# A change to a kernel

A Trainium2 kernel in raw Bass. Each change is traced through the code before it is run; then its result is given, and at the end why.

## The inputs

From the reference program:

~~~python
kernel_name = 'mk_seq_postln_d2_jaxref_r4_341c7e'
~~~

The reference program's inputs, by name, type and shape:

~~~text
L0_attn_x: float32 [4, 512, 512]
L0_attn_qk_w: float32 [512, 512]
L0_attn_vg_w: float32 [1024, 512]
L0_attn_o_w: float32 [512, 512]
L0_attn_a_w: float32 [16, 512]
L0_attn_b_w: float32 [16, 512]
L0_attn_b_bias: float32 [16]
L0_attn_beta_bias: float32 [16]
L0_attn_A_log: float32 [16]
L0_attn_dt_bias: float32 [16]
L0_attn_q_conv_w: float32 [256, 1, 4]
L0_attn_k_conv_w: float32 [256, 1, 4]
L0_attn_v_conv_w: float32 [512, 1, 4]
L0_ffn_gate_weight: float32 [8, 512]
L0_ffn_gate_up_weights: float32 [8, 704, 512]
L0_ffn_down_weights: float32 [8, 512, 352]
L0_ffn_shared_gate_up: float32 [1408, 512]
L0_ffn_shared_down: float32 [512, 704]
L1_attn_in_proj_w: float32 [2048, 512]
L1_attn_conv_w: float32 [1024, 4]
L1_attn_conv_b: float32 [1024]
L1_attn_x_proj_w: float32 [160, 1024]
L1_attn_dt_proj_w: float32 [1024, 128]
L1_attn_dt_proj_b: float32 [1024]
L1_attn_A_log: float32 [1024, 16]
L1_attn_D: float32 [1024]
L1_attn_out_proj_w: float32 [512, 1024]
L1_ffn_W_up: float32 [2048, 512]
L1_ffn_W_gate: float32 [2048, 512]
L1_ffn_W_down: float32 [512, 2048]
~~~

## The kernel

This version passes the check below. Parts that the changes do not touch are left out, as marked.

~~~python
from contextlib import ExitStack
import numpy as np
import concourse.bass as bass
from concourse import mybir
F32 = mybir.dt.float32
F32R = mybir.dt.float32r
U32 = mybir.dt.uint32
ALU = mybir.AluOpType
ACT = mybir.ActivationFunctionType
AX_X = mybir.AxisListType.X
ds = bass.ds
P = 128
B, T, D = 4, 512, 512
KT = D // P
NTOK = B * T
H, DK, DV = 16, 16, 32
CH = 16
NCH = T // CH
HG = 2
TL = HG * B
SCALE = DK ** -0.5
NQKV = 8
NPROJ = 12
E, FE = 8, 352
NC0 = 28
GUW = 2 * D + P
DI, NS, DTR = 1024, 16, 128
NDT = DI // P
F1 = 2048
NC1 = F1 // P
EPS_LN = 1e-5
EPS_L2 = 1e-6
EPS_RMS = float(np.finfo(np.float32).eps)
EPS_T = 1e-8
class Chain:
    def __init__(self, eng, sem, base=0):
        self.eng, self.sem, self.base, self.n = eng, sem, base, 0
    def link(self, ins):
        self.n += 1
        ins.then_inc(self.sem, 1)
        self.eng.wait_ge(self.sem, self.base + self.n)
STAGE = 4
def build(nc, a, out):
    ctx = ExitStack()
    with ctx:
        def sb(name, shape, dt=F32):
            return ctx.enter_context(nc.sbuf_tensor(name, shape, dt))
        def sem(name):
            return ctx.enter_context(nc.semaphore(name))
        def scratch(name, shape):
            return nc.dram_tensor(name, shape, F32).ap()
        nr = [0]
        def rview(at, size, pat=None, **kw):
            nr[0] += 1
            with nc.sbuf_tensor(f"skip{nr[0]}", [P, at], F32), nc.sbuf_tensor(f"r{nr[0]}", [P, size], F32R) as v:
                pass
            v = v[:]
            return v.rearrange(pat, **kw) if pat else v
# ... lines 59 to 62 left out
        hah = rview(44288, 1024, "p (s t) -> p s t", s=2)
        hal = rview(45312, 1024, "p (s t) -> p s t", s=2)
        cbh = rview(8192, 2048, "p (b t) -> p b t", b=B)
        cbl = rview(10240, 2048, "p (b t) -> p b t", b=B)
        xh = rview(17664, 4096, "p (s k t) -> p s k t", s=2, k=KT)
        xl = rview(21760, 4096, "p (s k t) -> p s k t", s=2, k=KT)
        txh = rview(8192, 2048, "p (k t) -> p k t", k=KT)
        txl = rview(10240, 2048, "p (k t) -> p k t", k=KT)
        tah = [rview(12288 + 1024 * i, 512) for i in range(3)] + [rview(16640, 512)]
        tal = [rview(12800 + 1024 * i, 512) for i in range(3)] + [rview(17152, 512)]
        qgu = [rview(17664 + 4096 * i, 4096, "p (c w m) -> p c w m", c=4, w=2) for i in range(4)]
        qdn = [rview(34048 + 4096 * i, 4096, "p (c m) -> p c m", c=8) for i in range(2)]
        ar = sb("arena", [P, 47104])
        def view(at, size, pat=None, **kw):
            v = ar[:, at:at + size]
            return v.rearrange(pat, **kw) if pat else v
        x = view(0, 8192, "p (k t) -> p k t", k=KT)
        KQ = view(0, 8192, "p (s l t) -> p s l t", s=2, l=TL)
        QT = view(8192, 4096, "p (l t) -> p l t", l=TL)
        LT = view(12288, 4096, "p (l t) -> p l t", l=TL)
        LTB = view(16384, 4096, "p (l t) -> p l t", l=TL)
        O = view(12288, 8192, "p (l c v) -> p l c v", l=TL, c=NCH)
        MT = view(20480, 4096, "p (l t) -> p l t", l=TL)
        AT = view(24576, 4096, "p (l t) -> p l t", l=TL)
        xin = view(20480, 8192, "p (k t) -> p k t", k=KT)
        V = view(28672, 8192, "p (l c v) -> p l c v", l=TL, c=NCH)
# ... lines 89 to 91 left out
        EX = 36864
# ... lines 93 to 98 left out
        PM = view(EX, 4096, "p (j l i) -> p j l i", j=CH, l=2 * TL)
        PT = view(EX + 4096, 4096, "p (j l i) -> p j l i", j=CH, l=2 * TL)
        ptmp = view(28672, 3600)
        KX = view(EX, 2048, "p (s l m) -> p s l m", s=2, l=TL)
        QX = view(EX + 2048, 2048, "p (s l m) -> p s l m", s=2, l=TL)
        TX = view(EX + 4096, 2048, "p (s l m) -> p s l m", s=2, l=TL)
        AX_ = view(EX + 6144, 2048, "p (s l m) -> p s l m", s=2, l=TL)
        KDX = view(EX + 8192, 2048, "p (s l m) -> p s l m", s=2, l=TL)
# ... lines 107 to 111 left out
        S = tA[:, 0:512].rearrange("p (s l v) -> p s l v", s=2, l=TL)
        R = tA[:, 512:1024].rearrange("p (s l v) -> p s l v", s=2, l=TL)
# ... lines 114 to 118 left out
        def const(n):
            c0[0] += n
            return cst[:, c0[0] - n:c0[0]]
# ... lines 122 to 135 left out
        malog = const(NDT * NS).rearrange("p (c n) -> p c n", c=NDT)
        epsc = sb("epsc", [P, 4])
        onesd = sb("onesd", [P, P])
        r_ix = sb("r_ix", [P, 4, 8], U32)
        dtb2 = sb("dtb2", [P, NDT])
        negA2 = sb("negA2", [P, NDT * NS])
        tsc = sb("tsc", [P, 16])
        negA = sb("negA", [H, 1])
        bb = sb("bb", [H, 1])
        psum = ctx.enter_context(nc.psum_tensor("psum", [P, 8, 512], F32))
        g_scr = scratch("g_scr", (B, P, 4 * T))
        v_tok = scratch("v_tok", (B, T, H * DV))
        o_tok = scratch("o_tok", (B, T, H * DV))
# ... lines 149 to 154 left out
        osq_ok ostd_ok on_ok o_out ol_in gl_in xl_in ot_mm on2 y_mm x_ok
        ln_mean ln_c ln_c2 ln_sq ln_var ln_std ln_done out_done dvx
        lg_mm rt_d rt_a rt_ok rt_mm cb_ok ci
        f_gu f_du f_g f_u f_c f_s f_up f_cb f_m1 f_act
        xw_in cw_used c_mm c_first c_ok c_sil xp_mm xd_ok bc_out dt_mm dt_ok sp_a sp_d sp_f du_ok out_mm res_ok
        da_ok db_ok sc hc_ok red_mm ys_ok y_ok z_mm z_ok
        f_gh f_gs f_dh f_ds f_hh f_hl xh_ok xl_ok cl_ok tw_in tdw_in th_ok tl_ok ab_ok sum_mm sc_ok tq_ok t_g t_u t_s t_up t_act t_dn pool_steps ach2 dch2 dch3""".split()
        names += [f"f_gin{i}" for i in range(4)] + [f"f_din{i}" for i in range(4)] + ["cw_in0", "cw_in1"] + [f"bc_in{q}" for q in range(2)]
        s = {n: sem(n) for n in names}
        lnsq = tmpA[:]
        lnstd = dec[:, 0:2].rearrange("p a t -> p (a t)")
        lnrs = dec[:, 2:4].rearrange("p a t -> p (a t)")
        ot = view(17664, 2048, "p (t c) -> p t c", t=KT)
# ... lines 168 to 194 left out
        BC = view(34048, 4096, "p (r w n t) -> p r w n t", r=2, w=2, n=2)
        dB = view(38144, 4096, "p (s j t) -> p s j t", s=4, j=2)
        dA = view(42240, 2048, "p (s j t) -> p s j t", s=2, j=2)
        cacc = view(44288, 1024, "p (s t) -> p s t", s=2)
        spu = view(44288, 2048)
        spe = tmpA[:].rearrange("p c t -> p (c t)")
        tgu = view(17664, NC1 * 1024, "p (c w m) -> p c w m", c=NC1, w=2)
        tdn = view(34048, NC1 * D, "p (c m) -> p c m", c=NC1)
        ts = view(42240, 1024, "p (s t) -> p s t", s=2)
        tu = view(43264, 1024, "p (s t) -> p s t", s=2)
        ta = view(44288, 1024, "p (s t) -> p s t", s=2)
        tg = view(8192, 4096)
        bc_scr = scratch("bc_scr", (B, 2 * NS, T))
        def attn_post_sync(sp):
            sp.wait_ge(s["o_out"], 256)
            sp.dma_start(x, a["x"]).then_inc(s["xl_in"], 16)
            sp.dma_start(wo, a["wo"]).then_inc(s["xl_in"], 16)
            for b in range(B):
                if b:
                    sp.wait_ge(s["on2"], 4 * b)
                sp.dma_start(ot, o_tok[b].rearrange("(t p) c -> p t c", p=P)).then_inc(s["ol_in"], 16)
                sp.dma_start(gl.rearrange("p c t -> p (c t)"), g_scr[b]).then_inc(s["ol_in"], 16)
            if STAGE == 1:
                sp.wait_ge(s["ln_done"], B)
                sp.dma_start(out, x).then_inc(s["out_done"], 16)
        def ln_act(act, q):
            square_act(act, q)
            root_act(act, q)
        def square_act(act, q):
            act.wait_ge(s["ln_c"], q + 1)
            nc.scalar.activation(lnsq, x[:, :, (q % B) * T:(q % B + 1) * T], ACT.Square).then_inc(s["ln_sq"], 1)
        def root_act(act, q):
            act.wait_ge(s["ln_var"], q + 1)
            nc.scalar.activation(lnstd, psum[:, 7], ACT.Sqrt, bias=epsc[:, 1:2]).then_inc(s["ln_std"], 1)
        def ln_dve(dve, q):
            center_dve(dve, q)
            scale_dve(dve, q)
        def center_dve(dve, q):
            v = nc.vector
            xb = x[:, :, (q % B) * T:(q % B + 1) * T]
            dve.wait_ge(s["ln_mean"], q + 1)
            v.tensor_tensor(xb, xb, psum[:, 7].unsqueeze(1).broadcast_to([P, KT, T]), ALU.subtract).then_inc(s["ln_c"], 1)
        def scale_dve(dve, q):
            v = nc.vector
            xb = x[:, :, (q % B) * T:(q % B + 1) * T]
            dve.wait_ge(s["ln_std"], q + 1)
            v.reciprocal(lnrs, lnstd).then_inc(s["ln_c2"], 1)
            dve.wait_ge(s["ln_c2"], q + 1)
            v.tensor_tensor(xb, xb, lnrs.unsqueeze(1).broadcast_to([P, KT, T]), ALU.mult).then_inc(s["ln_done"], 1)
        def ln_pe(pe, q):
            mean_pe(pe, q)
            var_pe(pe, q)
        def mean_pe(pe, q):
            mm = nc.tensor.matmul
            pe.wait_ge(s["x_ok"], q + 1)
            xb = x[:, :, (q % B) * T:(q % B + 1) * T]
            for k in range(KT):
                ins = mm(psum[:, 7], onesd[:], xb[:, k], start=(k == 0), stop=(k == KT - 1))
            ins.then_inc(s["ln_mean"], 1)
        def var_pe(pe, q):
            mm = nc.tensor.matmul
            pe.wait_ge(s["ln_sq"], q + 1)
            for k in range(KT):
                ins = mm(psum[:, 7], onesd[:], lnsq[:, k], start=(k == 0), stop=(k == KT - 1))
            ins.then_inc(s["ln_var"], 1)
# ... lines 260 to 272 left out
        OUT_BANK = (7, 4, 7, 6)
        ITS = 2 * NS // 2
        def slot_of(kind, b):
            if kind == "x":
                return 12 * b - 12 if b >= 2 else 4 * b
            if kind == "z":
                return 8 + 12 * b - 4 * (b == B - 1)
            return 16 + 12 * b - 4 * (b == B - 2) - 8 * (b == B - 1)
        def scan_sync(sp):
            sp.wait_ge(s["y_mm"], 2 * B)
            sp.dma_start(xpw, a["xpw"]).then_inc(s["xw_in"], 16)
            sp.dma_start(dtw, a["dtw"]).then_inc(s["xw_in"], 16)
            def load(kind, b, i):
                n = slot_of(kind, b) + i
                sp.wait_ge(s["cw_used"], n + 1)
                src = a["inw"][:, i + 4 * (kind == "z")] if kind != "out" else a["outw"][:, i]
                sp.dma_start(cw[:, n % 2], src).then_inc(s[f"cw_in{n % 2}"], 16)
            def store_bc(b):
                sp.wait_ge(s["xd_ok"], 2 * b + 1)
                sp.dma_start(bc_scr[b], bcs[0:2 * NS]).then_inc(s["bc_out"], 16)
                sp.wait_ge(s["bc_out"], 16 * (b + 1))
            def fill_bc(f):
                if f >= 2:
                    sp.wait_ge(s["hc_ok"], 4 * (f - 1))
                for w in range(2):
                    n0 = w * NS + 2 * (f % 8)
                    sp.dma_start(BC[:, f % 2, w].rearrange("p n t -> p (n t)"),
                                 bc_scr[f // 16, n0:n0 + 2].rearrange("n t -> (n t)").partition_broadcast(P)
                                 ).then_inc(s[f"bc_in{f % 2}"], 16)
# ... lines 302 to 321 left out
            for i in range(4):
                load("out", B - 1, i)
            if STAGE == 3:
                sp.wait_ge(s["ln_done"], 3 * B)
                sp.dma_start(out, x).then_inc(s["out_done"], 16)
        def ternary_sync(sp):
            sp.wait_ge(s["ln_done"], 3 * B)
            sp.dma_start(tgu.rearrange("p c w m -> p (c w m)"), a["gu1"]).then_inc(s["tw_in"], 16)
            sp.dma_start(tdn.rearrange("p c m -> p (c m)"), a["dn1"]).then_inc(s["tdw_in"], 16)
            for b in range(B):
                sp.wait_ge(s["ln_done"], 3 * B + b + 1)
                sp.dma_start(out[:, :, b * T:(b + 1) * T], x[:, :, b * T:(b + 1) * T]).then_inc(s["out_done"], 16)
        def moe_pool(pool):
            pool.wait_ge(s["on_ok"], 1)
            nc.gpsimd.memset(cbh[0:E + 1].bitcast(F32), 1.0).then_inc(s["ci"], 1)
# ... lines 337 to 339 left out
            with pool.Fori(0, B * NC0 // 2) as h:
                for u in range(2):
# ... lines 342 to 346 left out
                    pool.wait_ge(s["f_cb"], n + 2)
                    pool.wait_ge(s["f_hl"], n + 1)
                    nc.gpsimd.tensor_tensor(ha[:, u], hm[:, u], hc[:, u], ALU.mult).then_inc(s["f_act"], 1)
        def scan_pool(pool):
            for b in range(B):
                for it in range(ITS):
# ... lines 353 to 356 left out
                    for q in range(4):
                        k, j = 4 * f + q, 4 * h + 2 * (q % 2)
                        pool.wait_ge(s["red_mm"], k + 1)
                        nc.gpsimd.tensor_tensor(dB[:, q], du[:, j:j + 2],
                                                BC[:, f % 2, 0, q // 2].unsqueeze(1).broadcast_to([P, 2, T]),
                                                ALU.mult).then_inc(s["db_ok"], 1)
        def ternary_pool(pool):
            pool.sem_inc(s["t_act"], 2)
            with pool.Fori(0, B * NC1 // 2) as h:
                for u in range(2):
                    n = 2 * h + u
                    pool.wait_ge(s["t_s"], n + 2)
                    pool.wait_ge(s["t_up"], n + 2)
                    pool.wait_ge(s["tl_ok"], n + 1)
                    nc.gpsimd.tensor_tensor(ta[:, u], ts[:, u], tu[:, u], ALU.mult).then_inc(s["t_act"], 1)
        def route_act(act, b):
            act.wait_ge(s["rt_d"], 2 * b + 1)
            nc.scalar.activation(r_e, r_e, ACT.Exp).then_inc(s["rt_a"], 1)
            if b == 0:
                act.wait_ge(s["ci"], 2)
            act.wait_ge(s["rt_mm"], b + 1)
            nc.scalar.copy(cbh[0:E, b], psum[0:E, 7]).then_inc(s["cb_ok"], 1)
# ... lines 379 to 382 left out
            def evac(n, u):
                act.wait_ge(s["f_m1"], n + 1)
                act.wait_ge(s["f_g"], n + 1)
                nc.scalar.activation(hs[:, u % 2], psum[:, 4], ACT.Silu).then_inc(s["f_s"], 1)
                act.wait_ge(s["f_u"], n + 1)
                nc.scalar.copy(hu[:, u % 2], psum[:, 5]).then_inc(s["f_up"], 1)
                act.wait_ge(s["f_c"], n + 5)
                act.wait_ge(s["f_act"], n + 1)
                nc.scalar.copy(hc[:, u % 2], psum[:, 6]).then_inc(s["f_cb"], 1)
                act.wait_ge(s["f_act"], n + 3)
                act.wait_ge(s["f_du"], n + 3)
                nc.scalar.copy(hah[:, u % 2], ha[:, u % 2]).then_inc(s["f_hh"], 1)
            def round_x(b):
                if b >= 2:
                    act.wait_ge(s["y_mm"], B + b - 1)
                nc.scalar.copy(xh[:, b % 2], x[:, :, b * T:(b + 1) * T]).then_inc(s["xh_ok"], 1)
# ... lines 399 to 411 left out
        def scan_act(act):
# ... lines 413 to 417 left out
            def first_tap(b, c):
                act.wait_ge(s["c_mm"], NDT * b + c + 1)
                if b and c < 2:
                    act.wait_ge(s["sp_f"], 2 * b)
                if c >= 2:
                    act.wait_ge(s["c_sil"], NDT * b + c - 1)
                nc.scalar.activation(cacc[:, c % 2], psum[:, 4 + c % 2], ACT.Identity, scale=mamc[:, c, 3:4],
                                     bias=mamc[:, c, 4:5]).then_inc(s["c_first"], 1)
            def silu(b, c):
                act.wait_ge(s["c_ok"], 2 + NDT * b + c + 1)
                if b >= 2:
                    act.wait_ge(s["z_ok"], NDT * (b - 2) + c + 1)
                nc.scalar.activation(xs[:, b % 2, c], cacc[:, c % 2], ACT.Silu).then_inc(s["c_sil"], 1)
            def bc_out(b):
                act.wait_ge(s["xp_mm"], 2 * b + 1)
                if b:
                    act.wait_ge(s["bc_out"], 16 * b)
                nc.scalar.copy(bcs[0:2 * NS], psum[0:2 * NS, 6]).then_inc(s["xd_ok"], 1)
            def xdt_out(b):
                act.wait_ge(s["xp_mm"], 2 * b + 2)
                nc.scalar.copy(xdt, psum[:, 6]).then_inc(s["xd_ok"], 1)
            def dt_in(b, c0):
                for c in (c0, c0 + 1):
                    act.wait_ge(s["dt_mm"], NDT * b + c + 1)
                    if b >= 2 and c == 0:
                        act.wait_ge(s["y_mm"], 2 * B + b - 1)
                    nc.scalar.activation(dt[:, b % 2, c], psum[:, 4 + c % 2], ACT.Identity, bias=dtb2[:, c:c + 1]).then_inc(s["dt_ok"], 1)
            def exp_half(b, h):
                act.wait_ge(s["dt_ok"], 2 + NDT * b + 4 * h + 4)
                if b or h:
                    act.wait_ge(s["sp_f"], 2 * b + h)
                ch.link(nc.scalar.activation(spe, dt[:, b % 2, 4 * h:4 * h + 4].rearrange("p c t -> p (c t)"), ACT.Abs))
                nc.scalar.activation(spe, spe, ACT.Exp, scale=-1.0).then_inc(s["sp_a"], 1)
            def log_half(b, h):
                act.wait_ge(s["sp_d"], 2 * b + h + 1)
                nc.scalar.activation(spu, spu, ACT.Ln).then_inc(s["sp_a"], 1)
            def decays(b, it, q):
                h, k = it // 8, 4 * (ITS * b + it) + q
                if it % 8 == 0 and q == 0:
                    act.wait_ge(s["sp_f"], 2 * b + h + 1)
                act.wait_ge(s["sc"], 2 * k + 2)
                n = 2 * (it % 8) + q // 2
                for i in range(2):
                    j = 4 * h + 2 * (q % 2) + i
                    ins = nc.scalar.activation(dA[:, q % 2, i], dt[:, b % 2, j], ACT.Exp, scale=negA2[:, j * NS + n:j * NS + n + 1])
                ins.then_inc(s["da_ok"], 1)
            def sums_out(b, h):
                act.wait_ge(s["red_mm"], 4 + 4 * (ITS * b + 8 * h + 8))
                for i in range(4):
                    nc.scalar.copy(dt[:, b % 2, 4 * h + i], psum[:, i]).then_inc(s["ys_ok"], 1)
# ... lines 468 to 511 left out
                        if i == 57:
                            dt_in(nx, 2)
                            exp_half(nx, 0)
                        if i == 62:
                            log_half(nx, 0)
                            dt_in(nx, 4)
            sums_out(B - 1, 1)
            ln_act(act, 3 * B - 2)
            ln_act(act, 3 * B - 1)
        def ternary_act(act):
            act.sem_inc(s["t_s"], 1)
            act.sem_inc(s["t_up"], 1)
            act.wait_ge(s["ln_done"], 3 * B)
            for w in range(2):
                act.wait_ge(s["tw_in"], 16)
                for h in range(2):
                    nc.scalar.activation(tg.rearrange("p (c m) -> p c m", c=8), tgu[:, 8 * h:8 * h + 8, w], ACT.Abs,
                                         accum_out=tsc[:, 2 * w + h:2 * w + h + 1]).then_inc(s["ab_ok"], 1)
                    act.wait_ge(s["ab_ok"], 2 * w + h + 1)
            act.wait_ge(s["tdw_in"], 16)
            for h in range(2):
                nc.scalar.activation(tg.rearrange("p (c m) -> p c m", c=8), tdn[:, 8 * h:8 * h + 8], ACT.Abs,
                                     accum_out=tsc[:, 4 + h:5 + h]).then_inc(s["ab_ok"], 1)
                act.wait_ge(s["ab_ok"], 4 + h + 1)
            act.wait_ge(s["sc_ok"], 1)
            act.wait_ge(s["tq_ok"], 1)
            def evac(n, u):
                act.wait_ge(s["t_act"], n + 1)
                act.wait_ge(s["t_g"], n + 1)
                nc.scalar.activation(ts[:, u % 2], psum[:, 4], ACT.Silu, scale=tsc[:, 9:10]).then_inc(s["t_s"], 1)
                act.wait_ge(s["t_u"], n + 1)
                nc.scalar.activation(tu[:, u % 2], psum[:, 5], ACT.Identity, scale=tsc[:, 10:11]).then_inc(s["t_up"], 1)
                act.wait_ge(s["t_act"], n + 3)
                act.wait_ge(s["t_dn"], n + 1)
                nc.scalar.copy(tah[u], ta[:, u % 2]).then_inc(s["th_ok"], 1)
            for b in range(B):
                act.wait_ge(s["ln_done"], 3 * B)
                if b:
                    act.wait_ge(s["t_u"], NC1 * b)
                nc.scalar.copy(txh, x[:, :, b * T:(b + 1) * T]).then_inc(s["xh_ok"], 1)
                for c in range(4):
                    evac(NC1 * b + c, c)
                    if c == 2 and b:
                        square_act(act, 3 * B + b - 1)
                    if c == 3 and b:
                        root_act(act, 3 * B + b - 1)
                with act.Fori(1, NC1 // 4) as h:
                    for u in range(4):
                        evac(NC1 * b + 4 * h + u, u)
            ln_act(act, 4 * B - 1)
        def route_dve(dve, b, ch):
# ... lines 563 to 565 left out
            for t in range(4):
                ch.link(v.max(r_top[:, t], r_lg[:, t]))
                ch.link(v.max_index(r_ix[:, t], r_top[:, t], r_lg[:, t]))
            v.tensor_tensor(r_e, r_lg, r_top[:, :, 0:1].broadcast_to([P, 4, E]), ALU.subtract).then_inc(s["rt_d"], 1)
            ch.link(v.tensor_copy(r_ixf, r_ix[:]))
            io = iota8.unsqueeze(1).broadcast_to([P, 4, E])
# ... lines 572 to 581 left out
            dve.wait_ge(s["cb_ok"], b + 1)
            v.tensor_tensor(cbl[0:E, b], psum[0:E, 7], cbh[0:E, b].bitcast(F32), ALU.subtract).then_inc(s["cl_ok"], 1)
        def residual_only(dve, q):
            xb = x[:, :, (q % B) * T:(q % B + 1) * T]
            dve.wait_ge(s["y_mm"], q + 1)
            nc.vector.tensor_tensor(xb, xb, psum[:, 0:4], ALU.add).then_inc(s["x_ok"], 1)
        def moe_dve(dve):
            v = nc.vector
            def split_gu(n, u):
                dve.wait_ge(s[f"f_gin{u}"], 16 * n4(n, u))
                dve.wait_ge(s["f_c"], n + 3)
                v.tensor_copy(guh[:, u % 2], gu[:, u]).then_inc(s["f_gh"], 1)
                dve.wait_ge(s["f_gh"], n + 1)
                v.tensor_tensor(gul[:, u % 2], gu[:, u, 0:2 * D], guh[:, u % 2, 0:2 * D].bitcast(F32),
                                ALU.subtract).then_inc(s["f_gs"], 1)
            def split_dn(n, u):
                dve.wait_ge(s[f"f_din{u}"], 16 * n4(n, u))
                dve.wait_ge(s["f_du"], n + 3)
                v.tensor_copy(dnh[:, u % 2], dn[:, u]).then_inc(s["f_dh"], 1)
                dve.wait_ge(s["f_dh"], n + 1)
                v.tensor_tensor(dnl[:, u % 2], dn[:, u], dnh[:, u % 2].bitcast(F32), ALU.subtract).then_inc(s["f_ds"], 1)
            def rest(n, u):
                dve.wait_ge(s["f_hh"], n + 1)
                v.tensor_tensor(hal[:, u % 2], ha[:, u % 2], hah[:, u % 2].bitcast(F32), ALU.subtract).then_inc(s["f_hl"], 1)
            def rest_x(b):
                dve.wait_ge(s["xh_ok"], b + 1)
                v.tensor_tensor(xl[:, b % 2], x[:, :, b * T:(b + 1) * T], xh[:, b % 2].bitcast(F32), ALU.subtract).then_inc(s["xl_ok"], 1)
# ... lines 609 to 611 left out
                def n4(n, u):
                    return grp[0] + 1
# ... lines 614 to 636 left out
        def residual_dve(dve, q):
            xb = x[:, :, (q % B) * T:(q % B + 1) * T]
            dve.wait_ge(s["y_mm"], q + 1)
            nc.vector.tensor_tensor(xb, xb, psum[:, 0:4], ALU.add).then_inc(s["x_ok"], 1)
            dve.wait_ge(s["x_ok"], q + 1)
            ln_dve(dve, q)
        def scan_dve(dve):
# ... lines 644 to 647 left out
            def conv(b, c):
                dve.wait_ge(s["c_first"], NDT * b + c + 1)
                o, ps = cacc[:, c % 2], psum[:, 4 + c % 2]
                for j in (1, 2, 3):
                    ins = v.scalar_tensor_tensor(out=o[:, j:], in0=ps[:, 0:T - j], scalar=mamc[:, c, 3 - j:4 - j],
                                                 in1=o[:, j:], op0=ALU.mult, op1=ALU.add)
                    if j < 3:
                        ch.link(ins)
                ins.then_inc(s["c_ok"], 1)
            def log1p_parts(b, h):
                dve.wait_ge(s["sp_a"], 4 * b + 2 * h + 1)
                ch.link(v.tensor_scalar(spu, spe, 1.0, None, ALU.add))
                v.scalar_tensor_tensor(out=spe, in0=spu, scalar=-1.0, in1=spe, op0=ALU.add, op1=ALU.subtract).then_inc(s["sp_d"], 1)
            def softplus(b, h):
                d = dt[:, b % 2, 4 * h:4 * h + 4].rearrange("p c t -> p (c t)")
                dve.wait_ge(s["sp_d"], 2 * b + h + 1)
                dve.wait_ge(s["sp_a"], 4 * b + 2 * h + 2)
                ch.link(v.tensor_tensor(spu, spu, spe, ALU.subtract))
                v.scalar_tensor_tensor(out=d, in0=d, scalar=0.0, in1=spu, op0=ALU.max, op1=ALU.add).then_inc(s["sp_f"], 1)
            def times_dt(b, h):
                dve.wait_ge(s["sp_f"], 2 * b + h + 1)
                dve.wait_ge(s["c_sil"], NDT * b + 4 * h + 4)
                v.tensor_tensor(du[:, 4 * h:4 * h + 4], dt[:, b % 2, 4 * h:4 * h + 4], xs[:, b % 2, 4 * h:4 * h + 4],
                                ALU.mult).then_inc(s["du_ok"], 1)
            def scan(b, it, q):
                k = 4 * (ITS * b + it) + q
                dve.wait_ge(s["da_ok"], k + 1)
                dve.wait_ge(s["db_ok"], k + 1)
                for i in range(2):
                    v.tensor_tensor_scan(dB[:, q, i], dA[:, q % 2, i], dB[:, q, i], 0.0, ALU.mult, ALU.add).then_inc(s["sc"], 1)
                if k:
                    times_c(k - 1)
            def times_c(k):
                f, q = k // 4, k % 4
                if q == 0:
                    dve.wait_ge(s[f"bc_in{f % 2}"], 32 * (f // 2 + 1))
                dve.wait_ge(s["sc"], 4 + 2 * k + 2)
                v.tensor_tensor(dB[:, q], dB[:, q], BC[:, f % 2, 1, q // 2].unsqueeze(1).broadcast_to([P, 2, T]),
                                ALU.mult).then_inc(s["hc_ok"], 1)
            def gate(b, c):
                xc, yc = xs[:, b % 2, c], dt[:, b % 2, c]
                dve.wait_ge(s["ys_ok"], NDT * b + c + 1)
                v.scalar_tensor_tensor(out=yc, in0=xc, scalar=mamd[:, c:c + 1], in1=yc, op0=ALU.mult,
                                       op1=ALU.add).then_inc(s["y_ok"], 1)
                dve.wait_ge(s["y_ok"], NDT * b + c + 1)
                dve.wait_ge(s["z_mm"], NDT * b + c + 1)
                v.tensor_tensor(yc, yc, psum[:, 4 + c % 2], ALU.mult).then_inc(s["z_ok"], 1)
            def residual_tile(b, m):
                xb = x[:, m, b * T:(b + 1) * T]
                if m < 3:
                    dve.wait_ge(s["out_mm"], 3 * b + m + 1)
                else:
                    dve.wait_ge(s["y_mm"], 2 * B + b + 1)
                v.tensor_tensor(xb, xb, psum[:, OUT_BANK[m]], ALU.add).then_inc(s["res_ok" if m < 3 else "x_ok"], 1)
            for c in range(NDT):
                conv(0, c)
# ... lines 704 to 734 left out
                            softplus(nx, 0)
                        if i == 63:
                            times_dt(nx, 0)
            times_c(4 * ITS * B - 1)
            for c in range(NDT):
                gate(B - 1, c)
            ln_dve(dve, 3 * B - 2)
            for m in range(KT):
                residual_tile(B - 1, m)
            dve.wait_ge(s["x_ok"], 3 * B)
            ln_dve(dve, 3 * B - 1)
        def ternary_dve(dve):
            v = nc.vector
            ch = Chain(dve, s["dch3"])
            dve.wait_ge(s["sum_mm"], 1)
            ch.link(v.tensor_reduce(tsc[:, 6:9], psum[:, 7, 0:6].rearrange("p (w h) -> p w h", h=2), AX_X, ALU.add))
            ch.link(v.tensor_scalar(tsc[:, 6:9], tsc[:, 6:9], D / (F1 * D), EPS_T, ALU.mult, ALU.add))
            ch.link(v.tensor_scalar(tsc[:, 9:12], tsc[:, 6:9], -1.0, None, ALU.mult))
            ch.link(v.tensor_scalar(tsc[:, 12:15], tsc[:, 6:9], 0.5, None, ALU.mult))
            ch.link(v.tensor_scalar(tsc[:, 6:9], tsc[:, 6:9], -0.5, None, ALU.mult))
            dve.sem_inc(s["sc_ok"], 1)
            for w in range(3):
                for h in range(4):
                    m = tgu[:, 4 * h:4 * h + 4, w] if w < 2 else tdn[:, 4 * h:4 * h + 4]
                    q = qgu[h][:, :, w] if w < 2 else qdn[h // 2][:, 4 * (h % 2):4 * (h % 2) + 4]
                    k = tg[:, 0:2048].rearrange("p (c m) -> p c m", c=4)
                    ch.link(v.tensor_scalar(k, m, tsc[:, 12 + w:13 + w], None, ALU.is_gt))
                    ch.link(v.scalar_tensor_tensor(out=q, in0=m, scalar=tsc[:, 6 + w:7 + w], in1=k, op0=ALU.is_lt, op1=ALU.subtract))
            dve.sem_inc(s["tq_ok"], 1)
            def rest(n, u):
                dve.wait_ge(s["th_ok"], n + 1)
                v.tensor_tensor(tal[u], ta[:, u % 2], tah[u].bitcast(F32), ALU.subtract).then_inc(s["tl_ok"], 1)
            def residual(b):
                q = 3 * B + b
                xb = x[:, :, b * T:(b + 1) * T]
                dve.wait_ge(s["y_mm"], q + 1)
                v.scalar_tensor_tensor(out=xb, in0=psum[:, 0:4], scalar=tsc[:, 11:12], in1=xb, op0=ALU.mult,
                                       op1=ALU.add).then_inc(s["x_ok"], 1)
            for b in range(B):
                dve.wait_ge(s["xh_ok"], B + b + 1)
                v.tensor_tensor(txl, x[:, :, b * T:(b + 1) * T], txh.bitcast(F32), ALU.subtract).then_inc(s["xl_ok"], 1)
                if b:
                    residual(b - 1)
                for u in range(4):
                    rest(NC1 * b + u, u)
                    if b and u == 2:
                        center_dve(dve, 3 * B + b - 1)
                if b:
                    scale_dve(dve, 3 * B + b - 1)
                with dve.Fori(1, NC1 // 4) as h:
                    for u in range(4):
                        rest(NC1 * b + 4 * h + u, u)
            residual(B - 1)
            dve.wait_ge(s["x_ok"], 4 * B)
            ln_dve(dve, 4 * B - 1)
        def route_pe(pe, b):
            mm = nc.tensor.matmul
            pe.wait_ge(s["ln_done"], b + 1)
            for t in range(4):
                for k in range(KT):
# ... lines 795 to 801 left out
        def moe_pe(pe):
            mm = nc.tensor.matmul
            R = lambda v: v
            for b in range(B):
                def gate_up(n, u):
                    pe.wait_ge(s["f_gh"], n + 1)
                    for w, done, free in ((0, "f_g", "f_s"), (1, "f_u", "f_up")):
                        pe.wait_ge(s[free], n + 1)
                        if w == 0:
                            pe.wait_ge(s["f_gs"], n + 5)
                        for k in range(KT):
                            c = k * 256 + w * P
# ... lines 814 to 820 left out
                    mm(psum[:, 6], sel, cbh[0:E + 1, b], start=True, stop=False)
                    mm(psum[:, 6], sel, cbl[0:E + 1, b], start=False, stop=True).then_inc(s["f_c"], 1)
                def down(n, u, first=False, last=False):
                    pe.wait_ge(s["f_ds"], n + 5)
                    pe.wait_ge(s["f_hl"], n + 3)
                    for m in range(KT):
                        wh, wl = (v[:, u % 2, m * P:(m + 1) * P] for v in (dnh, dnl))
                        mm(psum[:, m], wh, hah[:, u % 2], start=first, stop=False)
                        mm(psum[:, m], wh, hal[:, u % 2], start=False, stop=False)
                        ins = mm(psum[:, m], wl, hah[:, u % 2], start=False, stop=last)
                    ins.then_inc(s["f_du"], 1)
# ... lines 832 to 854 left out
        def scan_pe(pe):
# ... lines 856 to 889 left out
            def xdt_part(b, h):
                if h == 0:
                    pe.wait_ge(s["xd_ok"], 2 * b + 1)
                for k in range(4 * h, 4 * h + 4):
                    ins = mm(psum[:, 6], xpw[:, k, 0:DTR], xs[:, b % 2, k], start=(k == 0), stop=(k == NDT - 1))
                if h:
                    ins.then_inc(s["xp_mm"], 1)
            def dt_tiles(b, c0):
                pe.wait_ge(s["xd_ok"], 2 * b + 2)
                pe.wait_ge(s["c_ok"], 2 + NDT * (b + 1))
                if b >= 2:
                    pe.wait_ge(s["res_ok"], 3 * (b - 2) + 2)
                for c in (c0, c0 + 1):
                    pe.wait_ge(s["dt_ok"], NDT * b + c + 1)
                    mm(psum[:, 4 + c % 2], dtw[:, c * P:(c + 1) * P], xdt, start=True, stop=True).then_inc(s["dt_mm"], 1)
            def sums(b, it, q):
                h, k = it // 8, 4 * (ITS * b + it) + q
                n = 2 * (it % 8) + q // 2
                if n == 0 and (b or h):
                    pe.wait_ge(s["ys_ok"], 4 * (2 * b + h))
                pe.wait_ge(s["hc_ok"], k + 1)
                for i in range(2):
                    ins = mm(psum[:, 2 * (q % 2) + i], ident, dB[:, q, i], start=(n == 0), stop=(n == NS - 1))
                ins.then_inc(s["red_mm"], 1)
            def z_tile(b, c):
                if c < 2:
                    pe.wait_ge(s["dt_ok"], 2 + NDT * min(b + 2, B))
                else:
                    pe.wait_ge(s["z_ok"], NDT * b + c - 1)
                proj("z", b, c, 4 + c % 2, "z_mm")
            def output(b, m, h):
                n = slot_of("out", b) + m
                if h == 0:
                    pe.wait_ge(s["z_ok"], NDT * (b + 1))
                    pe.wait_ge(s[f"cw_in{n % 2}"], 16 * (n // 2 + 1))
                    if m == 0 and b:
                        pe.wait_ge(s["ln_std"], 2 * B + b)
                    if m == 1 and b + 2 < B:
                        pe.wait_ge(s["c_ok"], 2 + NDT * (b + 3))
                    if m == 2:
                        pe.wait_ge(s["res_ok"], 3 * b + 1)
                    if m == 3:
                        pe.wait_ge(s["xd_ok"], 2 * min(b + 3, B))
                for k in range(4 * h, 4 * h + 4):
                    ins = mm(psum[:, OUT_BANK[m]], cw[:, n % 2, k * P:(k + 1) * P], dt[:, b % 2, k],
                             start=(k == 0), stop=(k == NDT - 1))
                if h:
                    ins.then_inc(s["cw_used"], 1)
                    pe.drain().then_inc(s["out_mm" if m < 3 else "y_mm"], 1)
            for c in range(NDT):
                x_tile(0, c)
# ... lines 941 to 966 left out
                        if i in (44, 46):
                            xdt_part(nx, (i - 44) // 2)
                        if i in (52, 54, 57, 61):
                            dt_tiles(nx, 2 * (52, 54, 57, 61).index(i))
            for c in range(NDT):
                z_tile(B - 1, c)
            ln_pe(pe, 3 * B - 2)
            for m in range(KT):
                for h in range(2):
                    output(B - 1, m, h)
            ln_pe(pe, 3 * B - 1)
        def ternary_pe(pe):
            mm = nc.tensor.matmul
            pe.wait_ge(s["ab_ok"], 6)
            mm(psum[:, 7, 0:6], onesd[:], tsc[:, 0:6], start=True, stop=True).then_inc(s["sum_mm"], 1)
            pe.wait_ge(s["tq_ok"], 1)
            R = lambda v: v
            for b in range(B):
                pe.wait_ge(s["xl_ok"], B + b + 1)
                def down(c):
                    pe.wait_ge(s["tl_ok"], NC1 * b + c + 3)
                    for m in range(KT):
                        w = qdn[c // 8][:, c % 8, m * P:(m + 1) * P]
                        mm(psum[:, m], w, tah[c % 4], start=(c == 0), stop=False)
                        ins = mm(psum[:, m], w, tal[c % 4], start=False, stop=(c == NC1 - 1))
                    ins.then_inc(s["t_dn"], 1)
                for c in range(NC1):
                    n = NC1 * b + c
                    for w, done, free in ((0, "t_g", "t_s"), (1, "t_u", "t_up")):
                        pe.wait_ge(s[free], n + 1)
                        for k in range(KT):
                            wt = qgu[c // 4][:, c % 4, w, k * P:(k + 1) * P]
                            mm(psum[:, 4 + w], wt, txh[:, k], start=(k == 0), stop=False)
                            ins = mm(psum[:, 4 + w], wt, txl[:, k], start=False, stop=(k == KT - 1))
                        ins.then_inc(s[done], 1)
                    if c == 2:
                        pe.wait_ge(s["x_ok"], 3 * B + b)
                    if c >= 2:
                        down(c - 2)
                    if c == 3 and b:
                        mean_pe(pe, 3 * B + b - 1)
                    if c == 4 and b:
                        var_pe(pe, 3 * B + b - 1)
                down(NC1 - 2)
                down(NC1 - 1)
                pe.drain().then_inc(s["y_mm"], 1)
            ln_pe(pe, 4 * B - 1)
        @block.sync
# ... lines 1015 to 1071 left out
            def expand(dst, src, i, done):
                nc.gpsimd.tensor_tensor(dst.rearrange("p l (h j) -> p l h j", h=8),
                                        src[:, :, ds(i * CH, CH)].unsqueeze(2).broadcast_to([P, TL, 8, CH]),
                                        bmask.unsqueeze(1).unsqueeze(3).broadcast_to([P, TL, 8, CH]),
                                        ALU.mult).then_inc(done, 1)
# ... lines 1077 to 1177 left out
            dve.sem_inc(s["f_gs"], 4)
            dve.sem_inc(s["f_ds"], 4)
            dve.sem_inc(s["f_hl"], 2)
            dve.sem_inc(s["tl_ok"], 2)
# ... lines 1182 to 1260 left out
            def expand(dst, src, i, done):
                v.tensor_tensor(dst.rearrange("p l (h j) -> p l h j", h=8),
                                src[:, :, ds(i * CH, CH)].unsqueeze(2).broadcast_to([P, TL, 8, CH]),
                                bmask.unsqueeze(1).unsqueeze(3).broadcast_to([P, TL, 8, CH]), ALU.mult).then_inc(done, 1)
# ... lines 1265 to 1301 left out
                v.tensor_tensor(xb, xb, psum[:, 0:4], ALU.add).then_inc(s["x_ok"], 1)
# ... lines 1303 to 1323 left out
                pe.sem_inc(s["red_mm"], 4)
                pe.sem_inc(s["t_dn"], 4)
# ... lines 1326 to 1328 left out
                def proj(c, bank, done):
                    for k in range(KT):
                        ins = mm(psum[:, bank], wproj[:, c, k], xb[:, k], start=(k == 0), stop=(k == KT - 1))
                    ins.then_inc(done, 1)
# ... lines 1333 to 1432 left out
def kernel(**inp):
# ... lines 1434 to 1437 left out
    def tiles(w):
        r, c = w.shape
        return np.ascontiguousarray(w.reshape(r // P, P, c // P, P).transpose(3, 0, 2, 1))
    def lhs(w):
        return np.ascontiguousarray(w.T.reshape(w.shape[1] // P, P, w.shape[0]).transpose(1, 0, 2))
    def flat(v):
        return v.reshape(P, -1)
# ... lines 1445 to 1468 left out
        np.eye(P, dtype=f), selk, selkT, delta, smask, bmask, dl16, iota8, convw, hp,
# ... lines 1470 to 1489 left out
    def gate_up(gt, upw, n):
        t = np.stack([gt.reshape(n, P, KT, P), upw.reshape(n, P, KT, P)])
        return t.transpose(1, 4, 3, 0, 2)
# ... lines 1493 to 1498 left out
    gu1 = np.stack([wu.reshape(NC1, P, KT, P), wg.reshape(NC1, P, KT, P)]).transpose(4, 1, 0, 3, 2).reshape(P, -1)
    dn1 = np.ascontiguousarray(wd.T).reshape(NC1, P, D).transpose(1, 0, 2).reshape(P, -1)
# ... lines 1501 to 1512 left out
    aps = {n: nc.dram_tensor(f"in_{n}", v.shape, mybir.dt.from_np(v.dtype), kind="ExternalInput").ap()
           for n, v in arrays.items()}
    out = nc.dram_tensor("out_x", (P, KT, NTOK), F32, kind="ExternalOutput").ap()
# ... lines 1516 to 1520 left out
~~~

## The check

Each version is built for the chip and then run in the instruction-level simulator with its race detector on. The run must end, and the outputs must be finite and agree with the reference within bounds. A version can fail by a data race, a semaphore race, a deadlock, NaN or inf, wrong values, a read of memory that it has not written, or a refusal by the build. The simulator fills memory that was never written with NaN and refuses most reads of bytes that still belong to an earlier tile.

## Change 1, to the kernel above

~~~diff
--- before.py
+++ after.py
@@ -66,12 +66,13 @@
         cbl = rview(10240, 2048, "p (b t) -> p b t", b=B)
         xh = rview(17664, 4096, "p (s k t) -> p s k t", s=2, k=KT)
         xl = rview(21760, 4096, "p (s k t) -> p s k t", s=2, k=KT)
-        txh = rview(8192, 2048, "p (k t) -> p k t", k=KT)
-        txl = rview(10240, 2048, "p (k t) -> p k t", k=KT)
-        tah = [rview(12288 + 1024 * i, 512) for i in range(3)] + [rview(16640, 512)]
-        tal = [rview(12800 + 1024 * i, 512) for i in range(3)] + [rview(17152, 512)]
-        qgu = [rview(17664 + 4096 * i, 4096, "p (c w m) -> p c w m", c=4, w=2) for i in range(4)]
-        qdn = [rview(34048 + 4096 * i, 4096, "p (c m) -> p c m", c=8) for i in range(2)]
+        txh = rview(17664, 2048, "p (k t) -> p k t", k=KT)
+        txl = rview(19712, 2048, "p (k t) -> p k t", k=KT)
+        tah = [rview(25856 + 1024 * i, 512) for i in range(4)]
+        tal = [rview(26368 + 1024 * i, 512) for i in range(4)]
+        GU_AT, DN_AT = (13568, 21760, 29952, 34048), (38144, 42240)
+        qgu = [rview(at, 4096, "p (c w m) -> p c w m", c=4, w=2) for at in GU_AT]
+        qdn = [rview(at, 4096, "p (c m) -> p c m", c=8) for at in DN_AT]
         ar = sb("arena", [P, 47104])
         def view(at, size, pat=None, **kw):
             v = ar[:, at:at + size]
@@ -139,7 +140,7 @@
         r_ix = sb("r_ix", [P, 4, 8], U32)
         dtb2 = sb("dtb2", [P, NDT])
         negA2 = sb("negA2", [P, NDT * NS])
-        tsc = sb("tsc", [P, 16])
+        tsc = sb("tsc", [P, 24])
         negA = sb("negA", [H, 1])
         bb = sb("bb", [H, 1])
         psum = ctx.enter_context(nc.psum_tensor("psum", [P, 8, 512], F32))
@@ -158,7 +159,7 @@
         f_gu f_du f_g f_u f_c f_s f_up f_cb f_m1 f_act
         xw_in cw_used c_mm c_first c_ok c_sil xp_mm xd_ok bc_out dt_mm dt_ok sp_a sp_d sp_f du_ok out_mm res_ok
         da_ok db_ok sc hc_ok red_mm ys_ok y_ok z_mm z_ok
-        f_gh f_gs f_dh f_ds f_hh f_hl xh_ok xl_ok cl_ok tw_in tdw_in th_ok tl_ok ab_ok sum_mm sc_ok tq_ok t_g t_u t_s t_up t_act t_dn pool_steps ach2 dch2 dch3""".split()
+        f_gh f_gs f_dh f_ds f_hh f_hl xh_ok xl_ok cl_ok tw_in th_ok tl_ok ab_ok sum_mm sc_ok tq_ok t_g t_u t_s t_up t_act t_dn pool_steps ach2 dch2 dch3""".split()
         names += [f"f_gin{i}" for i in range(4)] + [f"f_din{i}" for i in range(4)] + ["cw_in0", "cw_in1"] + [f"bc_in{q}" for q in range(2)]
         s = {n: sem(n) for n in names}
         lnsq = tmpA[:]
@@ -198,12 +199,12 @@
         cacc = view(44288, 1024, "p (s t) -> p s t", s=2)
         spu = view(44288, 2048)
         spe = tmpA[:].rearrange("p c t -> p (c t)")
-        tgu = view(17664, NC1 * 1024, "p (c w m) -> p c w m", c=NC1, w=2)
-        tdn = view(34048, NC1 * D, "p (c m) -> p c m", c=NC1)
-        ts = view(42240, 1024, "p (s t) -> p s t", s=2)
-        tu = view(43264, 1024, "p (s t) -> p s t", s=2)
-        ta = view(44288, 1024, "p (s t) -> p s t", s=2)
-        tg = view(8192, 4096)
+        tgu = [view(at, 4096, "p (c w m) -> p c w m", c=4, w=2) for at in GU_AT]
+        tdn = [view(at, 4096, "p (c m) -> p c m", c=8) for at in DN_AT]
+        tg = view(8192, 2048, "p (c m) -> p c m", c=4)
+        ts = view(10240, 1024, "p (s t) -> p s t", s=2)
+        tu = view(11264, 1024, "p (s t) -> p s t", s=2)
+        ta = view(12288, 1024, "p (s t) -> p s t", s=2)
         bc_scr = scratch("bc_scr", (B, 2 * NS, T))
         def attn_post_sync(sp):
             sp.wait_ge(s["o_out"], 256)
@@ -325,9 +326,6 @@
                 sp.wait_ge(s["ln_done"], 3 * B)
                 sp.dma_start(out, x).then_inc(s["out_done"], 16)
         def ternary_sync(sp):
-            sp.wait_ge(s["ln_done"], 3 * B)
-            sp.dma_start(tgu.rearrange("p c w m -> p (c w m)"), a["gu1"]).then_inc(s["tw_in"], 16)
-            sp.dma_start(tdn.rearrange("p c m -> p (c m)"), a["dn1"]).then_inc(s["tdw_in"], 16)
             for b in range(B):
                 sp.wait_ge(s["ln_done"], 3 * B + b + 1)
                 sp.dma_start(out[:, :, b * T:(b + 1) * T], x[:, :, b * T:(b + 1) * T]).then_inc(s["out_done"], 16)
@@ -515,37 +513,37 @@
                         if i == 62:
                             log_half(nx, 0)
                             dt_in(nx, 4)
+            act.wait_ge(s["red_mm"], 4 + 4 * ITS * B)
+            for i in range(2):
+                act.dma_start(tdn[i].rearrange("p c m -> p (c m)"), a["dn1"][:, 4096 * i:4096 * i + 4096]).then_inc(s["tw_in"], 16)
+            for i in range(4):
+                act.dma_start(tgu[i].rearrange("p c w m -> p (c w m)"), a["gu1"][:, 4096 * i:4096 * i + 4096]).then_inc(s["tw_in"], 16)
             sums_out(B - 1, 1)
-            ln_act(act, 3 * B - 2)
-            ln_act(act, 3 * B - 1)
+            square_act(act, 3 * B - 2)
+            root_act(act, 3 * B - 2)
         def ternary_act(act):
             act.sem_inc(s["t_s"], 1)
             act.sem_inc(s["t_up"], 1)
-            act.wait_ge(s["ln_done"], 3 * B)
-            for w in range(2):
-                act.wait_ge(s["tw_in"], 16)
-                for h in range(2):
-                    nc.scalar.activation(tg.rearrange("p (c m) -> p c m", c=8), tgu[:, 8 * h:8 * h + 8, w], ACT.Abs,
-                                         accum_out=tsc[:, 2 * w + h:2 * w + h + 1]).then_inc(s["ab_ok"], 1)
-                    act.wait_ge(s["ab_ok"], 2 * w + h + 1)
-            act.wait_ge(s["tdw_in"], 16)
-            for h in range(2):
-                nc.scalar.activation(tg.rearrange("p (c m) -> p c m", c=8), tdn[:, 8 * h:8 * h + 8], ACT.Abs,
-                                     accum_out=tsc[:, 4 + h:5 + h]).then_inc(s["ab_ok"], 1)
-                act.wait_ge(s["ab_ok"], 4 + h + 1)
+            act.wait_ge(s["tw_in"], 16 * 6)
+            for w in range(3):
+                for h in range(4):
+                    m = tgu[h][:, :, w] if w < 2 else tdn[h // 2][:, 4 * (h % 2):4 * (h % 2) + 4]
+                    nc.scalar.activation(tg, m, ACT.Abs, accum_out=tsc[:, 4 * w + h:4 * w + h + 1]).then_inc(s["ab_ok"], 1)
+                    act.wait_ge(s["ab_ok"], 4 * w + h + 1)
+            ln_act(act, 3 * B - 1)
             act.wait_ge(s["sc_ok"], 1)
-            act.wait_ge(s["tq_ok"], 1)
             def evac(n, u):
                 act.wait_ge(s["t_act"], n + 1)
                 act.wait_ge(s["t_g"], n + 1)
-                nc.scalar.activation(ts[:, u % 2], psum[:, 4], ACT.Silu, scale=tsc[:, 9:10]).then_inc(s["t_s"], 1)
+                nc.scalar.activation(ts[:, u % 2], psum[:, 4], ACT.Silu, scale=tsc[:, 15:16]).then_inc(s["t_s"], 1)
                 act.wait_ge(s["t_u"], n + 1)
-                nc.scalar.activation(tu[:, u % 2], psum[:, 5], ACT.Identity, scale=tsc[:, 10:11]).then_inc(s["t_up"], 1)
+                nc.scalar.activation(tu[:, u % 2], psum[:, 5], ACT.Identity, scale=tsc[:, 16:17]).then_inc(s["t_up"], 1)
                 act.wait_ge(s["t_act"], n + 3)
                 act.wait_ge(s["t_dn"], n + 1)
                 nc.scalar.copy(tah[u], ta[:, u % 2]).then_inc(s["th_ok"], 1)
             for b in range(B):
-                act.wait_ge(s["ln_done"], 3 * B)
+                act.wait_ge(s["y_mm"], 3 * B)
+                act.wait_ge(s["ln_done"], 2 * B + b + 1)
                 if b:
                     act.wait_ge(s["t_u"], NC1 * b)
                 nc.scalar.copy(txh, x[:, :, b * T:(b + 1) * T]).then_inc(s["xh_ok"], 1)
@@ -738,29 +736,41 @@
             times_c(4 * ITS * B - 1)
             for c in range(NDT):
                 gate(B - 1, c)
-            ln_dve(dve, 3 * B - 2)
+                if c == 3:
+                    center_dve(dve, 3 * B - 2)
+                if c == 6:
+                    scale_dve(dve, 3 * B - 2)
             for m in range(KT):
                 residual_tile(B - 1, m)
-            dve.wait_ge(s["x_ok"], 3 * B)
-            ln_dve(dve, 3 * B - 1)
         def ternary_dve(dve):
             v = nc.vector
             ch = Chain(dve, s["dch3"])
             dve.wait_ge(s["sum_mm"], 1)
-            ch.link(v.tensor_reduce(tsc[:, 6:9], psum[:, 7, 0:6].rearrange("p (w h) -> p w h", h=2), AX_X, ALU.add))
-            ch.link(v.tensor_scalar(tsc[:, 6:9], tsc[:, 6:9], D / (F1 * D), EPS_T, ALU.mult, ALU.add))
-            ch.link(v.tensor_scalar(tsc[:, 9:12], tsc[:, 6:9], -1.0, None, ALU.mult))
-            ch.link(v.tensor_scalar(tsc[:, 12:15], tsc[:, 6:9], 0.5, None, ALU.mult))
-            ch.link(v.tensor_scalar(tsc[:, 6:9], tsc[:, 6:9], -0.5, None, ALU.mult))
+            mean = tsc[:, 12:15]
+            ch.link(v.tensor_reduce(mean, psum[:, 7, 0:12].rearrange("p (w h) -> p w h", h=4), AX_X, ALU.add))
+            ch.link(v.tensor_scalar(mean, mean, D / (F1 * D), EPS_T, ALU.mult, ALU.add))
+            ch.link(v.tensor_scalar(tsc[:, 15:18], mean, -1.0, None, ALU.mult))
+            ch.link(v.tensor_scalar(tsc[:, 18:21], mean, 0.5, None, ALU.mult))
+            ch.link(v.tensor_scalar(tsc[:, 21:24], mean, -0.5, None, ALU.mult))
             dve.sem_inc(s["sc_ok"], 1)
-            for w in range(3):
-                for h in range(4):
-                    m = tgu[:, 4 * h:4 * h + 4, w] if w < 2 else tdn[:, 4 * h:4 * h + 4]
-                    q = qgu[h][:, :, w] if w < 2 else qdn[h // 2][:, 4 * (h % 2):4 * (h % 2) + 4]
-                    k = tg[:, 0:2048].rearrange("p (c m) -> p c m", c=4)
-                    ch.link(v.tensor_scalar(k, m, tsc[:, 12 + w:13 + w], None, ALU.is_gt))
-                    ch.link(v.scalar_tensor_tensor(out=q, in0=m, scalar=tsc[:, 6 + w:7 + w], in1=k, op0=ALU.is_lt, op1=ALU.subtract))
-            dve.sem_inc(s["tq_ok"], 1)
+            center_dve(dve, 3 * B - 1)
+            def quantise(w, h):
+                m = tgu[h][:, :, w] if w < 2 else tdn[h // 2][:, 4 * (h % 2):4 * (h % 2) + 4]
+                q = qgu[h][:, :, w] if w < 2 else qdn[h // 2][:, 4 * (h % 2):4 * (h % 2) + 4]
+                ch.link(v.tensor_scalar(tg, m, tsc[:, 18 + w:19 + w], None, ALU.is_gt))
+                v.scalar_tensor_tensor(out=q, in0=m, scalar=tsc[:, 21 + w:22 + w], in1=tg, op0=ALU.is_lt, op1=ALU.subtract
+                                       ).then_inc(s["tq_ok"], 1)
+                nq[0] += 1
+                dve.wait_ge(s["tq_ok"], nq[0])
+            nq = [0]
+            for h in range(4):
+                for w in range(3):
+                    quantise(w, h)
+                if h == 0:
+                    dve.wait_ge(s["xh_ok"], B + 1)
+                    v.tensor_tensor(txl, x[:, :, 0:T], txh.bitcast(F32), ALU.subtract).then_inc(s["xl_ok"], 1)
+                if h == 1:
+                    scale_dve(dve, 3 * B - 1)
             def rest(n, u):
                 dve.wait_ge(s["th_ok"], n + 1)
                 v.tensor_tensor(tal[u], ta[:, u % 2], tah[u].bitcast(F32), ALU.subtract).then_inc(s["tl_ok"], 1)
@@ -768,12 +778,12 @@
                 q = 3 * B + b
                 xb = x[:, :, b * T:(b + 1) * T]
                 dve.wait_ge(s["y_mm"], q + 1)
-                v.scalar_tensor_tensor(out=xb, in0=psum[:, 0:4], scalar=tsc[:, 11:12], in1=xb, op0=ALU.mult,
+                v.scalar_tensor_tensor(out=xb, in0=psum[:, 0:4], scalar=tsc[:, 17:18], in1=xb, op0=ALU.mult,
                                        op1=ALU.add).then_inc(s["x_ok"], 1)
             for b in range(B):
-                dve.wait_ge(s["xh_ok"], B + b + 1)
-                v.tensor_tensor(txl, x[:, :, b * T:(b + 1) * T], txh.bitcast(F32), ALU.subtract).then_inc(s["xl_ok"], 1)
                 if b:
+                    dve.wait_ge(s["xh_ok"], B + b + 1)
+                    v.tensor_tensor(txl, x[:, :, b * T:(b + 1) * T], txh.bitcast(F32), ALU.subtract).then_inc(s["xl_ok"], 1)
                     residual(b - 1)
                 for u in range(4):
                     rest(NC1 * b + u, u)
@@ -970,21 +980,26 @@
                             dt_tiles(nx, 2 * (52, 54, 57, 61).index(i))
             for c in range(NDT):
                 z_tile(B - 1, c)
-            ln_pe(pe, 3 * B - 2)
+                if c == 1:
+                    mean_pe(pe, 3 * B - 2)
+                if c == 5:
+                    var_pe(pe, 3 * B - 2)
             for m in range(KT):
                 for h in range(2):
                     output(B - 1, m, h)
-            ln_pe(pe, 3 * B - 1)
         def ternary_pe(pe):
             mm = nc.tensor.matmul
-            pe.wait_ge(s["ab_ok"], 6)
-            mm(psum[:, 7, 0:6], onesd[:], tsc[:, 0:6], start=True, stop=True).then_inc(s["sum_mm"], 1)
-            pe.wait_ge(s["tq_ok"], 1)
-            R = lambda v: v
+            pe.wait_ge(s["ab_ok"], 12)
+            mm(psum[:, 7, 0:12], onesd[:], tsc[:, 0:12], start=True, stop=True).then_inc(s["sum_mm"], 1)
+            pe.wait_ge(s["sc_ok"], 1)
+            mean_pe(pe, 3 * B - 1)
+            var_pe(pe, 3 * B - 1)
             for b in range(B):
                 pe.wait_ge(s["xl_ok"], B + b + 1)
                 def down(c):
                     pe.wait_ge(s["tl_ok"], NC1 * b + c + 3)
+                    if b == 0 and c % 4 == 0:
+                        pe.wait_ge(s["tq_ok"], 3 * (c // 4) + 3)
                     for m in range(KT):
                         w = qdn[c // 8][:, c % 8, m * P:(m + 1) * P]
                         mm(psum[:, m], w, tah[c % 4], start=(c == 0), stop=False)
@@ -992,6 +1007,8 @@
                     ins.then_inc(s["t_dn"], 1)
                 for c in range(NC1):
                     n = NC1 * b + c
+                    if b == 0 and c % 4 == 0:
+                        pe.wait_ge(s["tq_ok"], 3 * (c // 4) + 2)
                     for w, done, free in ((0, "t_g", "t_s"), (1, "t_u", "t_up")):
                         pe.wait_ge(s[free], n + 1)
                         for k in range(KT):
~~~

### Trace

1. Hunks in order.
- Arena views move: `txh` 17664, `txl` 19712, `tah` 25856+1024i, `tal` 26368+1024i, `qgu` at `GU_AT`, `qdn` at `DN_AT`.
- `tsc` grows from 16 to 24 columns.
- Semaphore `tdw_in` is dropped.
- `tgu` and `tdn` become lists at the same places; `tg` is 8192..10240, `ts` 10240, `tu` 11264, `ta` 12288.
- `ternary_sync` loses its loads and its `ln_done` 3B wait.
- `scan_act` issues six DMAs after a `red_mm` wait; LN 3B-1 leaves it.
- `ternary_act` does 12 Abs sums, then LN 3B-1; the x copy waits for `y_mm` and `ln_done` 2B+b+1.
- DVE splits LN 3B-2 among gates, moves LN 3B-1 into `ternary_dve`, and quantises per chunk with `tq_ok` counts.
- PE splits LN 3B-2 among z tiles and moves LN 3B-1 behind `sum_mm` and `sc_ok`.

2. Arena places. `tgu` covers 13568..17664, 21760..25856, 29952..34048 and 34048..38144; `tdn` covers 38144..42240 and 42240..46336. `txh`/`txl` fill 17664..21760 and `tah`/`tal` 25856..29952. `ta` ends at 13312. Nothing in the new map overlaps, and 46336 is inside 47104. `qgu[h]` sits exactly on `tgu[h]`, elementwise in place.

3. DMA slices. `gu1` is p, c, w, k, m, so one c is 1024 columns and four c are 4096; `dn1` has 512 per c, so eight are 4096. Offsets 4096*i match the views. Six DMAs share `tw_in`, and ACT waits for 96, the full total, so no partial count can satisfy it.

4. Do the DMAs overwrite live scan data? `red_mm` starts at 4 and gains 4\*16\*4 = 256, so 260 means the last `sums` matmul finished. That closes BC, dB, dA: the last `times_c` read BC before `hc_ok`, which `sums` awaited. `cacc` and `spu` belong to batch 3's start, finished earlier through `sp_f`. The places of `xs`, `dt`, `du` and `cw` are in lines left out, so whether 13568, 21760 and 29952 hold the dead halves, and whether `tg` at 8192 avoids `cw`, cannot be settled here.

5. Can the interleaved LN 3B-2 deadlock? PE: z0, z1, mean, z2..z5, var, z6, z7. DVE: gates 0..3, center, gates 4..6, scale, gate 7. z5 needs `z_ok` from gate 3, which precedes center. Var needs `ln_sq`, from ACT after center; ACT's `sums_out` only needs `red_mm`. Gate 5 needs z5, issued before var. Gate 6 needs z6, after var, and z6 needs gate 4. Scale needs root, after var. Every wait points backwards, so it drains. z tiles use banks 4 and 5, mean and var bank 7; `output(3,0)` awaits `ln_std` 2B+3 = 11, which is root of q = 10. Bank 7 is free by then.

6. Does the ternary phase deadlock? ACT: Abs 1..12, then square 11 needs center, which DVE runs after `sum_mm`. PE sums after `ab_ok` 12, awaits `sc_ok`, then mean and var. DVE after center quantises h = 0 (`tq_ok` 3), awaits `xh_ok` B+1, which ACT gives after root 11. Scale comes after h = 1. PE chunk 0 needs `xl_ok` B+1 and `tq_ok` 2; chunk 4 needs 5, the last group 11; `down(0)` needs 3, `down(12)` needs 12. Order w0, w1, w2 per h matches those counts. No cycle.

7. Scalars. Sums occupy `tsc` 0..11, mean 12..14, negative 15..17, half 18..20, minus half 21..23. Silu takes 15, Identity 16, the residual 17, all matching w = 0, 1, 2. The tensor_reduce takes 12 columns as (3, 4). Values hold.

8. x copy for b = 0: `ln_done` 9 covers batch 0, and for b = 3 it is 12, covering batch 3's scale. `y_mm` 3B = 12 follows the drain after `output(3,3)`, so `xs`, `dt` and `cw` reads are finished before `txh`, `tah` and `ts` are written. This closes.

9. Bank 7 around the removed `ln_pe(pe, 3 * B - 1)`. The removed call began with `pe.wait_ge(s["x_ok"], q + 1)`, that is 12, set by `residual_tile(3,3)`. `OUT_BANK = (7, 4, 7, 6)`, so `output(3,2)` leaves its result in bank 7 and DVE's `residual_tile(3,2)` reads `psum[:, 7]`. The next PE write of bank 7 is now `mm(psum[:, 7, 0:12], onesd[:], tsc[:, 0:12], start=True, stop=True)`. What orders it after that read?

10. PE waits between the two: `output(3,3)` awaits only `xd_ok` 8, an ACT count reached long before; then `ab_ok` 12. `ab_ok` comes from ACT, whose chain is `tw_in` 96, `root_act(3B-2)` and the Abs passes. `ln_var` 11 comes from before the outputs, and no line on that path waits for `res_ok` 12 or `x_ok` 12. The `x_ok` wait remains in `mean_pe`, but behind the sum matmul. `sc_ok` is also behind it. DVE's `sum_mm` wait orders the sum before the reduction, not the residual read before the sum.

11. Could PE program order help? `pe.drain().then_inc(s["out_mm" ...])` tells DVE that the tile is ready; nothing comes back. So a DVE read of bank 7 and a TensorE write of its columns 0..11 are unordered. The Trainium skill says that a TensorE write and a VectorE read in one bank and quadrant must be kept apart by semaphores, and that the chip does not arbitrate. In time the 12 MiB of loads and twelve Abs passes probably finish later than the residual, so the values may well be right; that is no ordering.

12. Weighing. Counts, scalars and chunk order hold, and no deadlock is found. The unordered pair on bank 7, from moving the `x_ok` wait behind the sum matmul, exists on every schedule as a missing edge. The unseen `cw` place is an open point only. A detector that follows semaphore order would be expected to report bank 7 first; the doubt is whether it judges by order or by actual overlap.

Verdict before the run: it fails with a data race (chance of passing: 17 in 100).

### Result

The version failed with a data race.

~~~text
PsumBankConflict: PSUM bank conflict (core 0): PE WRITE(psum) and the earlier DVE READ(psum) both use PSUM bank 7, partitions 0-31, and nothing orders them: the earlier instruction is DVE instruction #2252 and engine PE is only synchronized with DVE instructions through #2250.
Prior Instruction I-7545 : DVE TensorTensor wait:S[out_mm]>=12 out=[dt.float32@arena_set+5632:[[47104, 128], [1, 512]]] in=[dt.float32@arena_set+5632:[[47104, 128], [1, 512]], dt.float32@psum_set+3584:[[4096, 128], [1, 512]]] op=AluOpType.add  update:S[res_ok]++1
Current Instruction I-12080 :  PE Matmult wait:S[ab_ok]>=12 out=[dt.float32@psum_set+3584:[[4096, 128], [1, 12]]] in=[dt.float32@tsc_set:[[24, 128], [1, 12]], dt.float32@onesd_set:[[128, 128], [1, 128]]] start_tensor_calc=True stop_tensor_calc=True tile_size=(128, 128) tile_position=(0, 0)  update:S[sum_mm]++1
~~~

## Trying a fix

Steps 9 to 11 found it: DVE #2252, I-7545, is `residual_tile(3,2)` with `out_mm` 12, and PE I-12080 is the 12-column sum matmul behind `ab_ok` 12. PE needs the read's own completion, `res_ok` 12, before that matmul.

~~~diff
--- before.py
+++ after.py
@@ -991,4 +991,5 @@
             mm = nc.tensor.matmul
             pe.wait_ge(s["ab_ok"], 12)
+            pe.wait_ge(s["res_ok"], 3 * B)
             mm(psum[:, 7, 0:12], onesd[:], tsc[:, 0:12], start=True, stop=True).then_inc(s["sum_mm"], 1)
             pe.wait_ge(s["sc_ok"], 1)
~~~

`residual_tile` raises `res_ok` three times per batch, so 12 is exactly the reported read. DVE reaches it before its `sum_mm` wait, hence no cycle. Bank 7's later writes wait for `sc_ok`, and banks 4 and 6 are covered by the `x_ok` 12 wait in `mean_pe`. The remaining risk is a second fault behind this one, likely in arena places that rest on left-out lines, once the ternary phase runs further. Chance of passing: 84 in 100.

The patched version passed the check.

The run confirms that `res_ok` 12 orders the sum matmul after the bank 7 read, and the check found no second fault behind it; the patched version was not run on a chip. The patch cures the fault and takes back no part of the change. It gives up only the freedom of the sum matmul to precede that residual; what DVE does after its `sum_mm` wait already followed the residual in DVE's program order. The forecast's arena risk was a guess at left-out lines, and the check reported nothing there.

## Why change 1 failed

The deciding rule, from the Trainium skill and the message, is that a TensorE write and a VectorE read of one bank and quadrant need ordering. Before the change `mean_pe`, with its wait for `x_ok` 12, came ahead of the sum matmul and protected bank 7. The skill says that the chip does not arbitrate, so an overlap would do harm; whether the two overlap there, with the loads and twelve Abs passes in between, is not run.

The trace in hindsight. Steps 9 to 11 decided it. One statement is false: step 10, "`output(3,3)` awaits only `xd_ok` 8"; at `h == 0` it also awaits `z_ok` 32 and `cw_in1` 384. Gate 7 gives that `z_ok` before any residual of batch 3, and `cw_in1` 384 comes from SP's load behind `cw_used` 48, which PE gives after `output(3,1)`, so neither wait orders the bank 7 read. Step 4 left the places of `xs`, `dt`, `du` and `cw` open because those lines are left out, and step 8 leaned on the same places. The patched version keeps the layout and the load order unchanged, so under the check that doubt is settled. The doubt in step 12, order against actual overlap, is settled too: the message says "nothing orders them".

To carry over. When a phase's first PSUM write is moved ahead of a helper that opened with a wait, check which earlier accesses to that bank by another engine the wait covered, and whether a semaphore path still leads from each of them to the new first write.
